# A change to a kernel

A Trainium2 kernel in raw Bass. Each change is traced through the code before it is run; then its result is given, and at the end why.

## The inputs

The reference program's inputs, by name, type and shape:

~~~text
x: float32 [128, 32, 256]
itok_B_1_198: int32 [128]
itok_Bx257_0_4111: int32 [128, 257]
itok_B_37_3939: int32 [128]
L0_cond_weights: float32 [200, 32, 32]
L1_cond_Wq: float32 [256, 256]
L1_cond_Wk: float32 [128, 256]
L1_cond_Wv: float32 [128, 256]
L1_cond_Wo: float32 [256, 256]
L1_cond_q_norm_scale: float32 [32]
L1_cond_k_norm_scale: float32 [32]
L1_cond_k_blocks: float32 [4112, 4, 16, 32]
L1_cond_v_blocks: float32 [4112, 4, 16, 32]
~~~

## The kernel

This version passes the check below. Parts that the changes do not touch are left out, as marked.

~~~python
import numpy as np
import concourse.bass as bass
from concourse import mybir
from contextlib import ExitStack
F32 = mybir.dt.float32
BF16 = mybir.dt.bfloat16
I32 = mybir.dt.int32
ALU = mybir.AluOpType
ACT = mybir.ActivationFunctionType
AX = mybir.AxisListType
P = 128
B, T, D = 128, 32, 256
H, G, HD = 8, 4, 32
H2 = H // G
HALF = HD // 2
BLOCK, WINDOW = 16, 128
# ... lines 17 to 22 left out
BW = G * BLOCK * HD
TOK = G * HD
TPS = P // T
NT = B // TPS
NG = NT // 2
NS = 2 * NT
SLOTS = 11
PADDED = 16
BACK = WINDOW // BLOCK
WR = 3
KEYS = SLOTS * BLOCK
CH = KEYS // 2
OFFS = BLOCK // 2
NW = WR * B
ORDER = (2, 0, 1)
SKIP = 65536.0
# ... lines 39 to 67 left out
        "seq_in_tile": (p[:, None] % TPS == np.arange(TPS)[None, :]),
# ... lines 69 to 77 left out
def build(nc, at, x, cond, table, kv_lens, l0_w, wq, wk, wv, wo, q_scale, k_scale, k_blocks, v_blocks, consts, out):
    with ExitStack() as ctx:
        def sb(name, cols, dt=F32):
            return ctx.enter_context(nc.sbuf_tensor(name, [P, cols], dt))
        def sem(name):
            return ctx.enter_context(nc.semaphore(name))
        l0_rows = nc.dram_tensor("l0_rows", (B, T * HD), F32, kind="Internal").ap()
        new_rows = nc.dram_tensor("new_rows", (NW * BLOCK, 2 * TOK), F32, kind="Internal").ap()
        upd = [nc.dram_tensor(n, (NW, BW), F32, kind="Internal").ap() for n in ("updated_k", "updated_v")]
        X = sb("x_res", NT * D)
        Q = sb("q_rows", NT * D)
        CST = sb("consts", consts.shape[1])
        WO_T = sb("wo_t", H2 * D)
        WQ_T = sb("wq_t", 2 * D)[:, :]
        RSTD_Q = sb("rstd_q", NT * H)
        ROWS = sb("rows", NW)[:, :]
        small = sb("small", 600)
        ints = sb("ints", 120, I32)
        ARENA = sb("arena", 31744)
        def c(name, a=0, b=None):
            s, n = at[name]
            return CST[:, s + a:s + (n if b is None else b)]
# ... lines 100 to 107 left out
        slot_no, blk = cut(SLOTS), cut(PADDED)
# ... lines 109 to 111 left out
        match, miss = cut(SLOTS), cut(SLOTS)
        ss, sd = cut(HD), cut(HD)
        row_of, row_shifted, lost, rep_row, bits = cut(WR * BLOCK), cut(WR * BLOCK), cut(WR * BLOCK), cut(WR), cut(4)
# ... lines 115 to 123 left out
        def region(s, n):
            return ARENA[:, s:s + n]
        BASE = [[region(4096 * j + 2048 * kv, BW) for kv in range(2)] for j in range(WR)]
        W_RAW = region(8192, 1536).rearrange("p (o d) -> p o d", d=D)
        TBL_I = ARENA[:, 9728:9728 + NBLK].bitcast(I32)
        TBL = region(9728 + NBLK, NBLK)
        ANG = [region(10242 + 512 * i, NT * HALF) for i in range(3)]
        R0 = 12288
        MERGE = [region(R0 + 4096 * j, BLOCK * 2 * TOK) for j in range(WR)]
        ROW = region(R0, NT * 2 * TOK).rearrange("p (j c) -> p j c", c=2 * TOK)
        A1 = R0 + 8192
        L0_W = region(A1, NT * HD).rearrange("p (j d) -> p j d", d=HD)
        W_DIAG = [region(A1 + 1024 + P * i, P) for i in range(8)]
        W_DIAG4 = [region(A1 + 1024 + 512 * i, 512).rearrange("p (j s d) -> p j s d", j=4, s=TPS) for i in range(2)]
        W_KV = region(A1 + 2048, 2 * D).rearrange("p (c n) -> p c n", c=2)
# ... lines 139 to 144 stand in the diff
        def spare(at_, n):
            return Q[:, T * HD + at_:T * HD + at_ + n]
        MATCHES = spare(0, SLOTS * NW)
        LATER = region(0, 5 * B)
        SAME_B = [ARENA[:, 640 + NW // 2 * i:640 + NW // 2 * (i + 1)].bitcast(BF16) for i in range(WR)]
        LATER_B = [ARENA[:, 1216 + NW // 2 * i:1216 + NW // 2 * (i + 1)].bitcast(BF16) for i in range(WR)]
        COVER_B = ARENA[:, 1792:1792 + WR * BLOCK // 2].bitcast(BF16)
        SAME = [region(2048 + NW * i, NW) for i in range(2)]
        SAME_W = [region(2816 + NW * i, NW) for i in range(2)]
        LHS = [sb(f"lhs{i}", P)[:, :] for i in range(2)]
        LHS_TOK = sb("lhs_tok", P)[:, :]
        KG = [region(8192, BW), region(20480, BW)]
        VG = [region(10240, BW), region(22528, BW)]
        KT = [region(12288, BW), region(4096, BW)]
        V_LAID = [region(14336, BW), region(2048, BW)]
        PR = [region(4 * KEYS * i, 4 * KEYS).rearrange("p (u k) -> p u k", k=KEYS) for i in range(2)]
        PT = [region(16384 + 1024 * i, 1024) for i in range(4)]
        QT = [region(24576 + D * i, D) for i in range(2)]
# ... lines 163 to 169 stand in the diff
        REPEAT = ARENA[:, 31072:31136].bitcast(BF16)
        NMAX = [region(31136 + 4 * i, 4) for i in range(8)]
        SUMS = [region(31168 + 4 * i, 4) for i in range(8)]
        PS = [ctx.enter_context(nc.psum_tensor(f"bank{i}", [P, 512], F32)) for i in range(8)]
        S_PS = [PS[rg] for rg in range(TPS)]
        O_PS = [PS[2 * c_ + 1][:, 2 * KEYS:2 * KEYS + 128] for c_ in range(2)]
        P_PS, Y_PS = PS[4:6], PS[7][:, 0:D]
        consts_in, ints_in, wkv_in, wq_in, wo_in, gain_in, l0_got, l0_kept, l0_first_in, l0_in = (sem(n) for n in (
# ... lines 178 to 180 left out
        dve_step = sem("dve_step")
        spread_rhs, spread_ps, diag_set, rows_ps, rows_set = (sem(n) for n in (
            "spread_rhs", "spread_ps", "diag_set", "rows_ps", "rows_set"))
        cover_set, over_ps, lhs_tok_set, row_ps, row_set = (sem(n) for n in (
            "cover_set", "over_ps", "lhs_tok_set", "row_ps", "row_set"))
        base_set, lhs_set, idx_ps, idx_set = (sem(n) for n in (
            "base_set", "lhs_set", "idx_ps", "idx_set"))
        turned, kept_w, angles, sines, cosines, gains, tables_q, tables_k = (sem(n) for n in (
            "turned", "kept_w", "angles", "sines", "cosines", "gains", "tables_q", "tables_k"))
        l0_w_set, w_diag_set, l0_done, x1_kept, x1_turned, x1t_set, kv_done, kv_kept = (sem(n) for n in (
            "l0_w_set", "w_diag_set", "l0_done", "x1_kept", "x1_turned", "x1t_set", "kv_done", "kv_kept"))
        k_squared, k_summed, k_root, k_inverted, k_scaled, rows_filled, rows_out = (sem(n) for n in (
            "k_squared", "k_summed", "k_root", "k_inverted", "k_scaled", "rows_filled", "rows_out"))
        q_done, q_kept = (sem(n) for n in ("q_done", "q_kept"))
        base_in = [sem(f"base_in{j}") for j in range(WR)]
        rows_back = [[sem(f"{kv}_back{j}") for j in range(WR)] for kv in "kv"]
        laid = sem("laid")
        upd_k_stored, upd_v_stored = ([sem(f"upd_{kv}_stored{j}") for j in range(WR)] for kv in "kv")
        q_squared, q_summed, q_root, q_rstd = (sem(n) for n in ("q_squared", "q_summed", "q_root", "q_rstd"))
        k_in = [sem(f"k_in{i}") for i in range(2)]
        v_in = [sem(f"v_in{i}") for i in range(2)]
        kt_set, v_laid, q_scaled, qt_set, lower_set, mask_set, repeat_set = (sem(n) for n in (
            "kt_set", "v_laid", "q_scaled", "qt_set", "lower_set", "mask_set", "repeat_set"))
        scored, lowest, probs, p_turned, p_kept = (sem(n) for n in (
            "scored", "lowest", "probs", "p_turned", "p_kept"))
        v_spread = [[sem(f"v_spread{i}{b2}") for b2 in range(2)] for i in range(2)]
        inverted, summed_o, divided, at_set, y_done, y_set = (sem(n) for n in (
            "inverted", "summed_o", "divided", "at_set", "y_done", "y_set"))
# ... lines 209 to 217 stand in the diff
                     qk_gain[:, g0 + g:g0 + g + HALF].unsqueeze(1).to_broadcast([P, NT, HALF]))
                    for tab, half, trig, g in ((cos_tab, 0, cos, 0), (cos_tab, 1, cos, HALF),
                                               (sin_tab, 0, sin, HD + HALF), (sin_tab, 1, sin, 0))]
        def keys_of_chunk(n):
            a, b = KEY_CHUNKS[n]
            return ROW[:, a:b, 0:TOK]
        def chunk_flat(buf, n):
            a, b = KEY_CHUNKS[n]
            return buf[:, 0:(b - a) * TOK].rearrange("p (j c) -> p j c", c=TOK)
        def chunk_of(buf, n):
            a, b = KEY_CHUNKS[n]
            return buf[:, 0:(b - a) * TOK].rearrange("p (j g d) -> p j g d", g=G, d=HD)
# ... lines 230 to 236 left out
        def _(sp):
# ... lines 238 to 243 left out
            sp.dma_start(qk_gain[:, 0:HD], q_scale.rearrange("(o d) -> o d", o=1).to_broadcast([P, HD])).then_inc(gain_in, 16)
            sp.dma_start(qk_gain[:, 2 * HD:3 * HD], k_scale.rearrange("(o d) -> o d", o=1).to_broadcast([P, HD])).then_inc(gain_in, 16)
            sp.wait_ge(l0_got, 16)
            sp.dma_start(l0_rows, Q[:, 0:T * HD]).then_inc(l0_kept, 16)
# ... lines 248 to 261 left out
            sp.wait_ge(rows_out, 16 * NT)
            for j in ORDER:
                sp.dma_start(*read_back(j, 0)).then_inc(rows_back[0][j], 16)
# ... lines 265 to 268 left out
            def spread(g, p):
                sp.wait_ge(v_laid, 2 * g + 2)
                if not isinstance(g, int) or g >= 2:
                    sp.wait_ge(summed_o, 4 * g - 4)
                for b2 in range(2):
                    for rg in range(TPS):
                        first = T * rg + PADDED * b2
                        to = 1024 * b2 + 2 * P * rg
                        sp.dma_start(VR[p][0:CH, to:to + 2 * P], V_LAID[p][first:first + SLOTS, :]).then_inc(v_spread[p][b2], 16)
            def store(n, b2):
                sp.wait_ge(y_set, n + 1)
                sp.dma_start(out_tiles[bass.ds(n, 1)].rearrange("o p t -> p (o t)"), Y[b2]).then_inc(y_sent[b2], 16)
# ... lines 281 to 290 left out
            for b2 in range(2):
                sp.wait_ge(y_sent[b2], 16 * NG)
        @block.gpsimd
        def _(pool):
# ... lines 295 to 300 left out
            def add_eye(n):
                if n == 1:
                    pool.wait_ge(l0_in, 16)
                pool.tensor_tensor(L0_W[:, 8 * n:8 * n + 8, :], L0_W[:, 8 * n:8 * n + 8, :],
                                   c("eye_t").unsqueeze(1).to_broadcast([P, 8, HD]), ALU.add).then_inc(l0_w_set, 1)
                pool.wait_ge(l0_w_set, n + 1)
            def w_diag(q):
                if q >= 2:
                    pool.wait_ge(l0_done, 4 * (q - 1))
                wide = [P, 4, TPS, HD]
                pool.tensor_tensor(W_DIAG4[q % 2], L0_W[:, 4 * q:4 * q + 4, :].unsqueeze(2).to_broadcast(wide),
                                   c("same_quadrant").rearrange("p (s d) -> p s d", s=TPS).unsqueeze(1).to_broadcast(wide),
                                   ALU.mult).then_inc(w_diag_set, 1)
            def get_base(j):
                for kv, cache in enumerate((k_blocks, v_blocks)):
# ... lines 316 to 344 stand in the diff
                                        bounds_check=CACHE - 1, oob_is_err=False).then_inc(got[g % 2], 16)
            keys, values = (KG, k_in, k_blocks, upd[0]), (VG, v_in, v_blocks, upd[1])
            def gather_new(g, buf, got, new):
                pool.wait_ge(got[g % 2], 32 * (g // 2) + 16)
                pool.indirect_dma_start(buf[g % 2], None, new,
                                        bass.IndirectOffsetOnAxis(idx_upd[:, g:g + 1], 0),
                                        bounds_check=NW - 1, oob_is_err=False).then_inc(got[g % 2], 16)
            def scale_q(n):
                pool.tensor_tensor(QS[n % 2].rearrange("p (h d) -> p h d", d=HD),
                                   q3[:, n, :].rearrange("p (h d) -> p h d", d=HD),
                                   RSTD_Q[:, H * n:H * (n + 1)].unsqueeze(2).to_broadcast([P, H, HD]),
                                   ALU.mult).then_inc(q_scaled, 1)
            def mask(n):
# ... lines 358 to 361 left out
                pool.tensor_scalar(LOWER, c("neg_dist"), lo[:, n:n + 1], 0.0, ALU.add, ALU.max).then_inc(lower_set, 1)
                pool.tensor_scalar(UPPER, c("dist"), hi[:, n:n + 1], 0.0, ALU.subtract, ALU.max).then_inc(lower_set, 1)
                pool.wait_ge(lower_set, 2 * n + 2)
                pool.tensor_tensor(MASK[n % 2], UPPER, LOWER, ALU.add).then_inc(mask_set, 1)
            pool.wait_ge(q_rstd, 1)
# ... lines 367 to 371 left out
            pool.wait_ge(upd_k_stored[ORDER[0]], 16)
# ... lines 373 to 376 left out
            pool.wait_ge(upd_v_stored[ORDER[0]], 16)
            gather_cache(0, *values[:3])
            gather_cache(1, *keys[:3])
            gather_cache(1, *values[:3])
            for j in range(WR):
                pool.wait_ge(upd_v_stored[j], 16)
            gather_new(0, VG, v_in, upd[1])
            gather_new(1, KG, k_in, upd[0])
            gather_new(1, VG, v_in, upd[1])
            for n in range(NT - 2):
                g = n // 2 + 2
                if n % 2 == 0 and g < NG:
                    pool.wait_ge(kt_set, n + 2)
                    gather_cache(g, *keys[:3])
                    pool.wait_ge(v_laid, n + 2)
                    gather_cache(g, *values[:3])
                if n % 2 == 1 and g < NG:
# ... lines 394 to 400 stand in the diff
        def _(dve):
            steps = [0]
            def link(ins):
                steps[0] += 1
                ins.then_inc(dve_step, 1)
                dve.wait_ge(dve_step, steps[0])
            dve.wait_ge(ints_in, 32)
            link(dve.tensor_scalar(a_i, kv_i, 4, None, ALU.arith_shift_right))
            dve.tensor_copy(kv_f, kv_i).then_inc(dve_step, 1)
            dve.tensor_copy(TBL, TBL_I).then_inc(dve_step, 1)
            steps[0] += 2
            link(dve.tensor_copy(a_f, a_i))
            dve.wait_ge(consts_in, 16)
            dve.tensor_scalar(by_tile[:, 0:NT], c("in_tile"), kv_f, None, ALU.mult).then_inc(spread_rhs, 1)
            dve.tensor_scalar(by_tile[:, NT:2 * NT], c("in_tile"), a_f, None, ALU.mult).then_inc(spread_rhs, 1)
# ... lines 416 to 419 left out
            for s in range(SLOTS):
                dve.scalar_tensor_tensor(MATCHES[:, NBLK * s:NBLK * (s + 1)], c("column"), slot_no[:, s:s + 1], TBL,
                                         ALU.is_equal, ALU.mult, accum_out=blk[:, s:s + 1]).then_inc(dve_step, 1)
            steps[0] += SLOTS
            dve.wait_ge(dve_step, steps[0])
            for j in range(WR):
                dve.tensor_scalar(DIAG[:, B * j:B * (j + 1)], c("ident"), blk[:, BACK + j:BACK + j + 1], None,
                                  ALU.mult).then_inc(diag_set, 1)
            dve.tensor_copy(base_idx, blk[:, BACK:BACK + WR]).then_inc(base_set, 1)
# ... lines 429 to 444 left out
            for k in range(4):
                dve.tensor_scalar(bits_i[:, k:k + 1], kv_i, k, 1, ALU.arith_shift_right, ALU.bitwise_and).then_inc(dve_step, 1)
            later = LATER.rearrange("p (n b) -> p n b", b=B)
            b_row = c("b_row").unsqueeze(1)
            dve.tensor_scalar(later[:, 0:2, :], b_row.to_broadcast([P, 2, B]), c("p"), None, ALU.is_le).then_inc(dve_step, 1)
            dve.tensor_scalar(later[:, 2:5, :], b_row.to_broadcast([P, 3, B]), c("p"), None, ALU.is_lt).then_inc(dve_step, 1)
            steps[0] += 6
            dve.tensor_scalar(COVER_B[:, 0:BLOCK], c("off"), r_f, None, ALU.is_ge).then_inc(cover_set, 1)
            dve.memset(COVER_B[:, BLOCK:2 * BLOCK], 1.0).then_inc(cover_set, 1)
            dve.tensor_scalar(COVER_B[:, 2 * BLOCK:], c("off"), r_f, None, ALU.is_lt).then_inc(cover_set, 1)
            dve.wait_ge(dve_step, steps[0])
            dve.tensor_copy(bits, bits_i).then_inc(dve_step, 1)
            steps[0] += 1
            dve.wait_ge(rows_set, 1)
            for j in range(WR):
                own = blk[:, BACK + j:BACK + j + 1]
                dve.tensor_scalar(SAME_B[j], ROWS, own, None, ALU.is_equal).then_inc(cover_set, 1)
                dve.scalar_tensor_tensor(LATER_B[j], ROWS, own, LATER[:, B * (WR - 1 - j):B * (2 * WR - 1 - j)],
                                         ALU.is_equal, ALU.mult).then_inc(cover_set, 1)
            dve.wait_ge(cover_set, 3 + 2 * WR)
            for j in range(WR):
                dve.tensor_tensor_reduce(out=SAME_W[j % 2], in0=SAME_B[j], in1=c("writer"), scale=1.0, scalar=0.0,
                                         op0=ALU.mult, op1=ALU.max, accum_out=match[:, BACK + j:BACK + j + 1]).then_inc(dve_step, 1)
                steps[0] += 1
                dve.wait_ge(dve_step, steps[0])
            link(dve.tensor_scalar(rep_row, match[:, BACK:], -1.0, float(BLOCK), ALU.add, ALU.mult))
            dve.wait_ge(gain_in, 32)
            link(dve.tensor_scalar(qk_gain[:, 0:HD], qk_gain[:, 0:HD], 1.0, -SCALE, ALU.add, ALU.mult))
            link(dve.tensor_scalar(qk_gain[:, HD:2 * HD], qk_gain[:, 0:HD], -1.0, None, ALU.mult))
            link(dve.tensor_scalar(qk_gain[:, 2 * HD:3 * HD], qk_gain[:, 2 * HD:3 * HD], 1.0, None, ALU.add))
            dve.tensor_scalar(qk_gain[:, 3 * HD:4 * HD], qk_gain[:, 2 * HD:3 * HD], -1.0, None, ALU.mult).then_inc(gains, 1)
            dve.wait_ge(sines, 2)
            link(dve.tensor_tensor(a2, a2, a2, ALU.mult))
            dve.tensor_scalar(a2, a2, -2.0, 1.0, ALU.mult, ALU.add).then_inc(cosines, 1)
            dve.wait_ge(cosines, 1)
            for part in table_parts(COS_K, SIN_K, 2 * HD):
# ... lines 481 to 515 stand in the diff
                ta, tb = chunk_of(TA, n), chunk_of(TB, n)
                roots = slice(G * a, G * b)
                dve.wait_ge(kv_kept, b)
                dve.tensor_tensor(ta, k4, COS_K[:, a:b, :].unsqueeze(2).to_broadcast([P, b - a, G, HD]),
                                  ALU.mult).then_inc(dve_step, 1)
                for half in range(2):
                    dve.tensor_tensor(tb[:, :, :, HALF * half:HALF * (half + 1)],
                                      k4[:, :, :, HALF * (1 - half):HALF * (2 - half)],
                                      SIN_K[:, a:b, HALF * half:HALF * (half + 1)].unsqueeze(2)
                                      .to_broadcast([P, b - a, G, HALF]), ALU.mult).then_inc(dve_step, 1)
                steps[0] += 3
                dve.wait_ge(k_squared, n + 1)
                dve.tensor_reduce(SS_K[:, roots], SQ[:, 0:(b - a) * TOK].rearrange("p (h d) -> p h d", d=HD), AX.X,
                                  ALU.add).then_inc(k_summed, 1)
                dve.wait_ge(dve_step, steps[0])
                dve.tensor_tensor(ta, ta, tb, ALU.add).then_inc(dve_step, 1)
                steps[0] += 1
                dve.wait_ge(k_root, n + 1)
                dve.reciprocal(SD_K[:, roots], SD_K[:, roots]).then_inc(k_inverted, 1)
                dve.wait_ge(k_inverted, n + 1)
                dve.wait_ge(dve_step, steps[0])
                dve.tensor_tensor(k4, ta, SD_K[:, roots].rearrange("p (j g) -> p j g", g=G)
# ... lines 538 to 545 stand in the diff
            dve.tensor_copy(idx_cache, PS[6][:, 0:NG]).then_inc(idx_set, 1)
            dve.tensor_copy(idx_upd, PS[6][:, NG:2 * NG]).then_inc(idx_set, 1)
            def turn_q(n, b2):
                dve.wait_ge(q_scaled, n + 1)
# ... lines 550 to 572 stand in the diff
                dve.wait_ge(base_in[j], 32)
                dve.wait_ge(rows_back[kv][j], 16)
                covered = PS[7][:, BLOCK * j:BLOCK * (j + 1)].bitcast(I32).unsqueeze(1).unsqueeze(3).to_broadcast(wide)
                dve.copy_predicated(BASE[j][kv].rearrange("p (g o d) -> p g o d", g=G, o=BLOCK), covered,
                                    MERGE[j].rearrange("p (o c) -> p o c", o=BLOCK)[:, :, TOK * kv:TOK * (kv + 1)]
                                    .rearrange("p o (g d) -> p g o d", g=G)).then_inc(laid, 1)
            for n in range(Q_FIRST):
                rotate_q(n)
            for i in range(WR):
                lay_back(i)
# ... lines 583 to 590 stand in the diff
            def turn(buf, turned, got, done, g, p, half):
                dve.wait_ge(got[p], 16 * (g - p) + 32)
# ... lines 593 to 598 stand in the diff
                for r in range(2):
                    ins = dve.tensor_reduce(NMAX[m][:, 2 * r:2 * r + 2],
                                            S_PS[2 * c_ + r][:, 0:2 * KEYS].rearrange("p (y k) -> p y k", k=KEYS), AX.X, ALU.min)
                ins.then_inc(lowest, 1)
            def invert(j, m):
                dve.wait_ge(probs, j + 1)
                dve.reciprocal(SUMS[m], SUMS[m]).then_inc(inverted, 1)
            def divide(j, m):
                dve.wait_ge(inverted, j + 1)
                dve.wait_ge(summed_o, j + 1)
                c_, n2 = m % 2, m // 2 % 2
                to = ON[n2].rearrange("p (y r d) -> p y r d", y=2, d=HD)[:, :, 2 * c_:2 * c_ + 2, :]
                by = SUMS[m].rearrange("p (r y) -> p y r", y=2).unsqueeze(3).to_broadcast([P, 2, 2, HD])
                dve.tensor_tensor(to, O_PS[c_].rearrange("p (y r d) -> p y r d", y=2, d=HD), by, ALU.mult).then_inc(divided, 1)
            def turn_o(n, b2):
                dve.wait_ge(divided, 2 * n + 2)
                dve.transpose(AT[b2].rearrange("p (u t) -> p u t", t=T),
                              ON[b2].rearrange("p (u d) -> p u d", d=HD)).then_inc(at_set, 1)
            def add_res(n, b2, sent):
                dve.wait_ge(y_done, n + 1)
                if sent is not None:
                    dve.wait_ge(y_sent[b2], sent)
                dve.tensor_tensor(Y[b2], Y_PS, X[:, bass.ds(D * n, D)], ALU.add).then_inc(y_set, 1)
            def stage(n, m, i):
                b2, p, loop = m % 2, m // 2 % 2, not isinstance(n, int)
                new, more = loop or n < NT, loop or n + 2 < NT
                g = 2 * i + p
                for c_ in range(2):
                    j, m8 = 2 * n + c_, (2 * m + c_) % 8
                    if more and c_ == 0:
                        turn(KG, KT, k_in, kt_set, g + 1, 1 - p, b2)
                    if loop or 2 <= j < NS + 2:
                        invert(j - 2, (m8 - 2) % 8)
                    if new:
                        lowest_of(j, m8)
                    if loop or 4 <= j < NS + 4:
                        divide(j - 4, (m8 - 4) % 8)
                    if c_ == 0 and (loop or n + 1 < NT):
                        turn_q(n + 1, 1 - b2)
                    if c_ == 1 and (loop or 2 <= n < NT + 2):
                        turn_o(n - 2, b2)
# ... lines 640 to 649 stand in the diff
            for n in range(NT - 4, NT + 3):
                stage(n, n % 4, n // 4)
        @block.scalar
        def _(act):
            act.wait_ge(rows_ps, 1)
            act.activation(ROWS, PS[7][:, 0:NW], ACT.Copy).then_inc(rows_set, 1)
            for half in range(2):
                act.wait_ge(turned, half + 1)
                act.activation(W_KV[:, half, :], PS[half][:, 0:D], ACT.Copy).then_inc(kept_w, 1)
            act.wait_ge(angles, 1)
            act.activation(ANG[1], ANG[0], ACT.Sin).then_inc(sines, 1)
            act.activation(ANG[2], ANG[0], ACT.Sin, scale=0.5).then_inc(sines, 1)
            def keep_x1(j):
                act.wait_ge(l0_done, j + 1)
                act.activation(x3[:, j, :], PS[j % 2][:, 0:D], ACT.Copy).then_inc(x1_kept, 1)
            def keep_x1t(j):
                act.wait_ge(x1_turned, j + 1)
                act.activation(XT[j], PS[2 + j % 2][:, 0:D], ACT.Copy).then_inc(x1t_set, 1)
            def keep_kv(j):
                act.wait_ge(kv_done, j + 1)
                act.activation(ROW[:, j, :], PS[4 + j % 2][:, 0:D], ACT.Copy).then_inc(kv_kept, 1)
            def square_keys(n):
                if n:
                    act.wait_ge(k_summed, n)
                act.wait_ge(kv_kept, KEY_CHUNKS[n][1])
                act.activation(chunk_flat(SQ, n), keys_of_chunk(n), ACT.Square).then_inc(k_squared, 1)
            def root_keys(n):
                roots = slice(G * KEY_CHUNKS[n][0], G * KEY_CHUNKS[n][1])
                act.wait_ge(k_summed, n + 1)
                act.activation(SD_K[:, roots], SS_K[:, roots], ACT.Sqrt, bias=c("eps"), scale=1.0 / HD).then_inc(k_root, 1)
            keep_x1(0)
            for j in range(NT):
                if j == 2:
                    fill = new_rows.rearrange("(n r) c -> n (r c)", r=BLOCK // 2)
                    act.dma_start(fill, k_blocks.rearrange("n g o d -> n (g o d)")[0:fill.shape[0], :]).then_inc(rows_filled, 16)
                keep_x1t(j)
                if j + 1 < NT:
# ... lines 687 to 693 stand in the diff
                for n, (square_at, root_at) in enumerate(KEY_STEPS):
                    if j == square_at:
                        square_keys(n)
                    if j == root_at:
                        root_keys(n)
            keep_kv(NT - 1)
            root_keys(KC - 2)
            square_keys(KC - 1)
            def keep_q(j):
# ... lines 703 to 729 stand in the diff
            def exps(j, m):
                c_ = m % 2
                act.wait_ge(lowest, j + 1)
                for r in range(2):
                    if r == 1 and (not isinstance(j, int) or j >= 4):
                        act.wait_ge(divided, j - 3)
                    for y in range(2):
                        u = 2 * r + y
                        ins = act.activation(PR[c_][:, u, :], S_PS[2 * c_ + r][:, KEYS * y:KEYS * (y + 1)], ACT.Exp,
                                             bias=NMAX[m][:, u:u + 1], scale=-1.0, accum_out=SUMS[m][:, u:u + 1])
                ins.then_inc(probs, 1)
            def keep_p(j, m):
                act.wait_ge(p_turned, j + 1)
# ... lines 743 to 764 stand in the diff
                stage(j, j, j // 4)
            with act.Fori(1, NT // 4 - 1) as i:
                for m in range(8):
                    stage(8 * i + m, m, 2 * i + m // 4)
            for j in range(NS - 8, NS + 1):
                stage(j, j % 8, j // 4)
        @block.tensor
        def _(pe):
# ... lines 773 to 775 left out
            pe.matmul(PS[6][:, 0:2 * NT], c("token_of_seq"), by_tile, start=True, stop=True).then_inc(spread_ps, 1)
            pe.wait_ge(diag_set, WR)
            pe.matmul(PS[7][:, 0:NW], c("ones"), DIAG[:, 0:NW], start=True, stop=True).then_inc(rows_ps, 1)
# ... lines 779 to 783 left out
            def layer0(j):
# ... lines 785 to 788 left out
                pe.matmul(PS[j % 2][:, 0:D], W_DIAG[j % 8], x3[:, j, :], start=True, stop=True).then_inc(l0_done, 1)
# ... lines 790 to 809 left out
            def count_writers():
                pe.wait_ge(cover_set, 3 + 2 * WR)
# ... lines 812 to 817 left out
                ins.then_inc(over_ps, 1)
            def spread_rows():
                pe.wait_ge(lhs_tok_set, 1)
                pe.matmul(PS[6][:, 128:128 + NT], LHS_TOK, c("in_tile"), start=True, stop=True).then_inc(row_ps, 1)
            def spread_pages():
                pe.wait_ge(lhs_set, 1)
                pe.wait_ge(row_set, 1)
                for i in range(2):
                    ins = pe.matmul(PS[6][:, NG * i:NG * (i + 1)], LHS[i], c("in_group"), start=True, stop=True)
                ins.then_inc(idx_ps, 1)
            pe.wait_ge(kept_w, 2)
            layer0(0)
            for j in range(NT):
                pe.wait_ge(x1_kept, j + 1)
                for half in range(2):
                    ins = pe.transpose(PS[2 + j % 2][:, P * half:P * (half + 1)], x3[:, j, P * half:P * (half + 1)], ident)
                ins.then_inc(x1_turned, 1)
                if j + 1 < NT:
# ... lines 836 to 846 stand in the diff
            for j in range(NT):
                if j < 4:
                    pe.wait_ge(kv_kept, NT)
                else:
                    pe.wait_ge(q_kept, j - 3)
                for half in range(2):
                    ins = pe.matmul(PS[2 + j % 4][:, 0:D], XT[j][:, P * half:P * (half + 1)],
                                    WQ_T[:, D * half:D * (half + 1)], start=(half == 0), stop=(half == 1))
                ins.then_inc(q_done, 1)
            def keys_of(buf, g, b2):
                return buf[:, 512 * g:512 * (g + 1)].rearrange("p (c k) -> p c k", c=2)[:, :, P * b2:P * b2 + CH]
            def score(j, m):
                c_, n2, p = m % 2, m // 2 % 2, m // 4 % 2
# ... lines 860 to 876 left out
            def turn_p(j, m):
                for u in range(4):
                    for ch in range(2):
                        for x in range(2):
                            at_ = 64 * (2 * u + ch)
# ... lines 882 to 885 left out
            def attend(m):
                c_, n2, p = m % 2, m // 2 % 2, m // 4 % 2
                for r in range(2):
                    for y in range(2):
                        for ch in range(2):
                            for x in range(2):
                                at_ = 512 * x + 64 * (2 * (2 * r + y) + ch)
# ... lines 893 to 905 left out
            def stage(j, m, n, i):
                loop = not isinstance(j, int)
# ... lines 908 to 911 left out
                if loop or 4 <= j < NS + 4:
                    pe.wait_ge(p_kept, j - 3)
                    if m % 2 == 0:
                        pe.wait_ge(v_spread[1 - m // 4][m // 2 % 2], 64 * (i + m // 4))
# ... lines 916 to 954 left out
~~~

## The check

Each version is built for the chip and then run in the instruction-level simulator with its race detector on. The run must end, and the outputs must be finite and agree with the reference within bounds. A version can fail by a data race, a semaphore race, a deadlock, NaN or inf, wrong values, a read of memory that it has not written, or a refusal by the build. The simulator fills memory that was never written with NaN and refuses most reads of bytes that still belong to an earlier tile.

## Change 1, to the kernel above

~~~diff
--- before.py
+++ after.py
@@ -139,6 +139,7 @@
         XT = [Q[:, D * j:D * (j + 1)] for j in range(NT)]
         SQ, TA, TB = (region(24576 + 1024 * i, 1024) for i in range(3))
         DIAG = SQ[:, 0:512]
+        TA_LATE, TB_LATE = region(28672, 512), region(29696, 512)
         TABS = [region(27648 + 1024 * i, NT * HD).rearrange("p (j d) -> p j d", d=HD) for i in range(4)]
         COS_Q, SIN_Q, COS_K, SIN_K = TABS
         SS_K, SD_K = RSTD_Q[:, 0:NT * G], RSTD_Q[:, NT * G:2 * NT * G]
@@ -163,7 +164,7 @@
         VR = [region(6144, BW), region(25088, BW)]
         ON = [region(27136 + D * i, D) for i in range(2)]
         AT = [region(27648 + D * i, D) for i in range(2)]
-        Y = [region(28160 + D * i, D) for i in range(2)]
+        Y = [region(1408 + D * i, D) for i in range(2)]
         QS = [region(30208 + D * i, D) for i in range(2)]
         MASK = [ARENA[:, 30720 + 88 * i:30720 + 88 * (i + 1)].bitcast(BF16) for i in range(2)]
         LOWER, UPPER = region(30896, KEYS), region(31200, KEYS)
@@ -209,9 +210,14 @@
         y_sent = [sem(f"y_sent{i}") for i in range(2)]
         KEY_CHUNKS = ((0, 8), (8, 16), (16, 24), (24, 28), (28, NT))
         KC = len(KEY_CHUNKS)
-        KEY_STEPS = ((9, 18), (19, 25), (26, 30), (31, None))
-        QC, QN = 8, NT // 8
-        Q_FIRST = 5
+        KEY_STEPS = ((9, 12), (17, 24), (25, 28), (29, None))
+        Q_PARTS = tuple((j, j + 4) for j in range(0, 24, 4)) + tuple((j, j + 2) for j in range(24, NT, 2))
+        Q_FIRST, Q_AHEAD, QC = 4, 6, len(Q_PARTS)
+        def q_part(j):
+            return next(n for n, (a, b) in enumerate(Q_PARTS) if a <= j < b)
+        def q_buffers(n):
+            a, b = Q_PARTS[n]
+            return [buf[:, 0:D * (b - a)] for buf in ((SQ, TA, TB) if n < Q_AHEAD else (WQ_T, TA_LATE, TB_LATE))]
         def table_parts(cos_tab, sin_tab, g0):
             sin, cos = (a.rearrange("p (j f) -> p j f", f=HALF) for a in (ANG[1], ANG[2]))
             return [(tab[:, :, HALF * half:HALF * (half + 1)], trig,
@@ -316,29 +322,33 @@
                     pool.indirect_dma_start(BASE[j][kv], None, cache.rearrange("n g o d -> n (g o d)"),
                                             bass.IndirectOffsetOnAxis(base_idx[:, j:j + 1], 0),
                                             bounds_check=CACHE - 1, oob_is_err=False).then_inc(base_in[j], 16)
-            def put_rows(n):
-                pool.wait_ge(k_scaled, n + 1)
-                for j in range(*KEY_CHUNKS[n]):
+            def put_rows(a, b):
+                for j in range(a, b):
+                    for n in range(KC):
+                        if j == KEY_CHUNKS[n][0]:
+                            pool.wait_ge(k_scaled, n + 1)
                     pool.indirect_dma_start(new_rows, bass.IndirectOffsetOnAxis(row_idx[:, j:j + 1], 0), ROW[:, j, :], None,
                                             bounds_check=NW * BLOCK - 1, oob_is_err=False).then_inc(rows_out, 16)
             for q in range(8):
                 if q % 2 == 0:
                     add_eye(q // 2)
                 w_diag(q)
-                if q == 5:
-                    pool.wait_ge(lhs_set, 1)
+                if q == 4:
+                    pool.wait_ge(base_set, 1)
                     pool.wait_ge(kept_w, 4)
                     pool.wait_ge(tables_k, 4)
                     pool.wait_ge(tables_q, 4)
-                    pool.wait_ge(lhs_tok_set, 1)
                     get_base(ORDER[0])
+                    get_base(1)
+                if q == 5:
+                    pool.wait_ge(row_set, 1)
+                    pool.wait_ge(rows_filled, 16)
+                    put_rows(0, 3)
                 if q == 6:
-                    get_base(ORDER[1])
-                    get_base(ORDER[2])
-            pool.wait_ge(row_set, 1)
-            pool.wait_ge(rows_filled, 16)
-            for n in range(KC):
-                put_rows(n)
+                    put_rows(3, 7)
+            pool.wait_ge(lhs_set, 1)
+            get_base(0)
+            put_rows(7, NT)
             def gather_cache(g, buf, got, cache):
                 pool.indirect_dma_start(buf[g % 2], None, cache.rearrange("n g o d -> n (g o d)"),
                                         bass.IndirectOffsetOnAxis(idx_cache[:, g:g + 1], 0),
@@ -394,7 +404,7 @@
                     gather_new(g, KG, k_in, upd[0])
                     gather_new(g, VG, v_in, upd[1])
                 pool.wait_ge(qt_set, n + 1)
-                pool.wait_ge(q_rstd, (n + 2) // QN + 1)
+                pool.wait_ge(q_rstd, q_part(n + 2) + 1)
                 scale_q(n + 2)
                 mask(n + 2)
         @block.vector
@@ -481,35 +491,6 @@
                 dve.tensor_tensor(*part, ALU.mult).then_inc(tables_k, 1)
             for part in table_parts(COS_Q, SIN_Q, 0):
                 dve.tensor_tensor(*part, ALU.mult).then_inc(tables_q, 1)
-            for s in range(BACK):
-                same = SAME[s % 2]
-                link(dve.tensor_scalar(same, ROWS, blk[:, s:s + 1], None, ALU.is_equal))
-                dve.tensor_tensor_reduce(out=SAME_W[s % 2], in0=same, in1=c("writer"), scale=1.0, scalar=0.0,
-                                         op0=ALU.mult, op1=ALU.max, accum_out=match[:, s:s + 1]).then_inc(dve_step, 1)
-                steps[0] += 1
-            dve.wait_ge(dve_step, steps[0])
-            link(dve.tensor_scalar(miss, match, 0.0, SKIP, ALU.is_gt, ALU.mult))
-            link(dve.tensor_tensor(blk[:, 0:SLOTS], blk[:, 0:SLOTS], miss, ALU.add))
-            lhs = [a.rearrange("p (s k) -> p s k", k=PADDED) for a in LHS]
-            place = c("seq_of_slot").unsqueeze(2).to_broadcast([P, 8, PADDED])
-            link(dve.tensor_tensor(lhs[0], blk.unsqueeze(1).to_broadcast([P, 8, PADDED]), place, ALU.mult))
-            link(dve.tensor_scalar(miss, match, 0.0, SKIP, ALU.is_equal, ALU.mult))
-            link(dve.scalar_tensor_tensor(blk[:, 0:SLOTS], match, -1.0, miss, ALU.add, ALU.add))
-            dve.tensor_tensor(lhs[1], blk.unsqueeze(1).to_broadcast([P, 8, PADDED]), place, ALU.mult).then_inc(lhs_set, 1)
-            per_off = [P, WR, BLOCK]
-            dve.wait_ge(over_ps, 1)
-            dve.tensor_tensor(row_of.rearrange("p (j o) -> p j o", o=BLOCK), c("off").unsqueeze(1).to_broadcast(per_off),
-                              rep_row.unsqueeze(2).to_broadcast(per_off), ALU.add).then_inc(dve_step, 1)
-            steps[0] += 1
-            link(dve.tensor_scalar(lost, PS[6][:, 64:64 + WR * BLOCK], 0.0, SKIP, ALU.is_gt, ALU.mult))
-            link(dve.tensor_tensor(row_of, row_of, lost, ALU.add))
-            for by, wide, bit, at_, to in ((8, 39, 3, row_of, row_shifted), (4, 35, 2, row_shifted, row_of),
-                                           (2, 33, 1, row_of, row_shifted), (1, T, 0, row_shifted, row_of)):
-                link(dve.tensor_tensor(lost[:, 0:wide], at_[:, by:by + wide], at_[:, 0:wide], ALU.subtract))
-                link(dve.scalar_tensor_tensor(to[:, 0:wide], lost[:, 0:wide], bits[:, bit:bit + 1], at_[:, 0:wide],
-                                              ALU.mult, ALU.add))
-            dve.tensor_tensor(LHS_TOK.rearrange("p (s t) -> p s t", t=T), row_of[:, 0:T].unsqueeze(1).to_broadcast([P, TPS, T]),
-                              c("seq_in_tile").unsqueeze(2).to_broadcast([P, TPS, T]), ALU.mult).then_inc(lhs_tok_set, 1)
             def rope_keys(n):
                 a, b = KEY_CHUNKS[n]
                 k4 = keys_of_chunk(n).rearrange("p j (g d) -> p j g d", d=HD)
@@ -538,8 +519,37 @@
                                   .unsqueeze(3).to_broadcast([P, b - a, G, HD]), ALU.mult).then_inc(k_scaled, 1)
                 dve.wait_ge(k_scaled, n + 1)
             rope_keys(0)
+            per_off = [P, WR, BLOCK]
+            dve.wait_ge(over_ps, 1)
+            dve.tensor_tensor(row_of.rearrange("p (j o) -> p j o", o=BLOCK), c("off").unsqueeze(1).to_broadcast(per_off),
+                              rep_row.unsqueeze(2).to_broadcast(per_off), ALU.add).then_inc(dve_step, 1)
+            steps[0] += 1
+            link(dve.tensor_scalar(lost, PS[6][:, 64:64 + WR * BLOCK], 0.0, SKIP, ALU.is_gt, ALU.mult))
+            link(dve.tensor_tensor(row_of, row_of, lost, ALU.add))
+            for by, wide, bit, at_, to in ((8, 39, 3, row_of, row_shifted), (4, 35, 2, row_shifted, row_of),
+                                           (2, 33, 1, row_of, row_shifted), (1, T, 0, row_shifted, row_of)):
+                link(dve.tensor_tensor(lost[:, 0:wide], at_[:, by:by + wide], at_[:, 0:wide], ALU.subtract))
+                link(dve.scalar_tensor_tensor(to[:, 0:wide], lost[:, 0:wide], bits[:, bit:bit + 1], at_[:, 0:wide],
+                                              ALU.mult, ALU.add))
+            dve.tensor_tensor(LHS_TOK.rearrange("p (s t) -> p s t", t=T), row_of[:, 0:T].unsqueeze(1).to_broadcast([P, TPS, T]),
+                              c("seq_in_tile").unsqueeze(2).to_broadcast([P, TPS, T]), ALU.mult).then_inc(lhs_tok_set, 1)
             dve.wait_ge(row_ps, 1)
             dve.tensor_copy(row_idx, PS[6][:, 128:128 + NT]).then_inc(row_set, 1)
+            for s in range(BACK):
+                same = SAME[s % 2]
+                link(dve.tensor_scalar(same, ROWS, blk[:, s:s + 1], None, ALU.is_equal))
+                dve.tensor_tensor_reduce(out=SAME_W[s % 2], in0=same, in1=c("writer"), scale=1.0, scalar=0.0,
+                                         op0=ALU.mult, op1=ALU.max, accum_out=match[:, s:s + 1]).then_inc(dve_step, 1)
+                steps[0] += 1
+            dve.wait_ge(dve_step, steps[0])
+            link(dve.tensor_scalar(miss, match, 0.0, SKIP, ALU.is_gt, ALU.mult))
+            link(dve.tensor_tensor(blk[:, 0:SLOTS], blk[:, 0:SLOTS], miss, ALU.add))
+            lhs = [a.rearrange("p (s k) -> p s k", k=PADDED) for a in LHS]
+            place = c("seq_of_slot").unsqueeze(2).to_broadcast([P, 8, PADDED])
+            link(dve.tensor_tensor(lhs[0], blk.unsqueeze(1).to_broadcast([P, 8, PADDED]), place, ALU.mult))
+            link(dve.tensor_scalar(miss, match, 0.0, SKIP, ALU.is_equal, ALU.mult))
+            link(dve.scalar_tensor_tensor(blk[:, 0:SLOTS], match, -1.0, miss, ALU.add, ALU.add))
+            dve.tensor_tensor(lhs[1], blk.unsqueeze(1).to_broadcast([P, 8, PADDED]), place, ALU.mult).then_inc(lhs_set, 1)
             for n in range(1, KC):
                 rope_keys(n)
             dve.wait_ge(idx_ps, 1)
@@ -550,23 +560,25 @@
                 dve.transpose(QT[b2].rearrange("p (h t) -> p h t", t=T),
                               QS[b2].rearrange("p (h d) -> p h d", d=HD)).then_inc(qt_set, 1)
             def rotate_q(n):
-                tiles = slice(QN * n, QN * (n + 1))
+                a, b = Q_PARTS[n]
+                tiles, j = slice(a, b), b - a
+                sq, ta, tb = q_buffers(n)
                 qt = q3[:, tiles, :].rearrange("p j (h d) -> p j h d", d=HD)
-                ta, tb = (a.rearrange("p (j h d) -> p j h d", j=QN, h=H) for a in (TA, TB))
-                wide = [P, QN, H, HD]
+                ta, tb = (buf.rearrange("p (j h d) -> p j h d", j=j, h=H) for buf in (ta, tb))
+                wide = [P, j, H, HD]
                 dve.wait_ge(q_squared, n + 1)
-                dve.tensor_reduce(ss, SQ.rearrange("p (h d) -> p h d", d=HD), AX.X, ALU.add).then_inc(q_summed, 1)
+                dve.tensor_reduce(ss[:, 0:H * j], sq.rearrange("p (h d) -> p h d", d=HD), AX.X, ALU.add).then_inc(q_summed, 1)
                 dve.tensor_tensor(ta, qt, COS_Q[:, tiles, :].unsqueeze(2).to_broadcast(wide), ALU.mult).then_inc(dve_step, 1)
                 for half in range(2):
                     dve.tensor_tensor(tb[:, :, :, HALF * half:HALF * (half + 1)],
                                       qt[:, :, :, HALF * (1 - half):HALF * (2 - half)],
-                                      SIN_Q[:, tiles, HALF * half:HALF * (half + 1)].unsqueeze(2).to_broadcast([P, QN, H, HALF]),
+                                      SIN_Q[:, tiles, HALF * half:HALF * (half + 1)].unsqueeze(2).to_broadcast([P, j, H, HALF]),
                                       ALU.mult).then_inc(dve_step, 1)
                 steps[0] += 3
                 dve.wait_ge(dve_step, steps[0])
                 link(dve.tensor_tensor(qt, ta, tb, ALU.add))
                 dve.wait_ge(q_root, n + 1)
-                dve.reciprocal(RSTD_Q[:, QN * H * n:QN * H * (n + 1)], sd).then_inc(q_rstd, 1)
+                dve.reciprocal(RSTD_Q[:, H * a:H * b], sd[:, 0:H * j]).then_inc(q_rstd, 1)
             def lay_back(i):
                 kv, j = LAYS[i]
                 wide = [P, G, BLOCK, HD]
@@ -583,8 +595,7 @@
             rotate_q(Q_FIRST)
             for i in range(WR, 2 * WR):
                 lay_back(i)
-            for n in range(Q_FIRST + 1, QC):
-                rotate_q(n)
+            rotate_q(Q_FIRST + 1)
             dve.tensor_copy(REPEAT.rearrange("p (r t) -> p r t", t=T),
                             c("eye_t").unsqueeze(1).to_broadcast([P, P // T, T])).then_inc(repeat_set, 1)
             turn_q(0, 0)
@@ -593,6 +604,13 @@
                 cols = slice(BW // 2 * half, BW // 2 * (half + 1))
                 dve.transpose(turned[p][:, cols].rearrange("p (g k o) -> p g o k", g=G, o=OFFS),
                               buf[p][:, cols].rearrange("p (g o d) -> p g o d", g=G, d=HD)).then_inc(done, 1)
+            def lay_v(g, p, half):
+                dve.wait_ge(v_in[p], 16 * (g - p) + 32)
+                if not isinstance(g, int) or g >= 2:
+                    for b2 in range(2):
+                        dve.wait_ge(v_spread[p][b2], 32 * (g - p))
+                dve.tensor_copy(V_LAID[p].rearrange("p (o c g d) -> p c o g d", o=OFFS, c=2, d=HD)[:, half, :, :, :],
+                               VG[p].rearrange("p (g o d) -> p o g d", g=G, d=HD)[:, OFFS * half:OFFS * (half + 1), :, :]).then_inc(v_laid, 1)
             def lowest_of(j, m):
                 c_ = m % 2
                 dve.wait_ge(scored, j + 1)
@@ -640,10 +658,15 @@
                     if c_ == 1 and (loop or 3 <= n):
                         sent = 16 * (g - 2 if b2 == 0 else g - 1)
                         add_res(n - 3, 1 - b2, sent if loop or n >= 5 else None)
+                    if not loop and 1 <= n <= 2:
+                        lay_v(n - 1, n - 1, c_)
+                    elif b2 == 1 and (loop or n + 1 < NT):
+                        lay_v(g + 1, 1 - p, c_)
             for half in range(2):
                 turn(KG, KT, k_in, kt_set, 0, 0, half)
             for n in range(4):
                 stage(n, n, 0)
+                rotate_q(Q_AHEAD + n)
             with dve.Fori(1, NT // 4 - 1) as i:
                 for m in range(4):
                     stage(4 * i + m, m, i)
@@ -687,7 +710,7 @@
                     keep_x1(j + 1)
                 if j:
                     keep_kv(j - 1)
-                if j == 8:
+                if j == 6:
                     for o in range(2):
                         act.wait_ge(turned, 3 + o)
                         act.activation(*((WO_T[:, :], PS[7][:, :]), (WQ_T, PS[6][:, :]))[o], ACT.Copy).then_inc(kept_w, 1)
@@ -703,27 +726,31 @@
                 act.wait_ge(q_done, j + 1)
                 act.activation(Q[:, D * j:D * (j + 1)], PS[2 + j % 4][:, 0:D], ACT.Copy).then_inc(q_kept, 1)
             def root_q(n):
+                a, b = Q_PARTS[n]
                 act.wait_ge(q_summed, n + 1)
-                act.activation(sd, ss, ACT.Sqrt, bias=c("eps"), scale=1.0 / HD).then_inc(q_root, 1)
+                act.activation(sd[:, 0:H * (b - a)], ss[:, 0:H * (b - a)], ACT.Sqrt, bias=c("eps"), scale=1.0 / HD).then_inc(q_root, 1)
             def square_q(n):
-                act.wait_ge(q_kept, QN * n + QN)
-                act.activation(SQ, Q[:, QN * D * n:QN * D * (n + 1)], ACT.Square).then_inc(q_squared, 1)
-            for j in range(QN):
-                keep_q(j)
-            root_keys(KC - 1)
-            square_q(0)
-            for n in range(1, QC):
-                for j in range(QN * n, QN * (n + 1)):
+                a, b = Q_PARTS[n]
+                act.wait_ge(q_kept, b)
+                if n:
+                    act.wait_ge(q_summed, n)
+                act.activation(q_buffers(n)[0], Q[:, D * a:D * b], ACT.Square).then_inc(q_squared, 1)
+            for n in range(Q_AHEAD):
+                for j in range(*Q_PARTS[n]):
                     keep_q(j)
-                root_q(n - 1)
-                if n >= 2:
-                    act.wait_ge(q_rstd, n - 1)
-                square_q(n)
-                if n == Q_FIRST:
-                    act.wait_ge(rows_out, 16 * NT)
+                if n == 0:
+                    root_keys(KC - 1)
+                else:
+                    root_q(n - 1)
+                if n == Q_FIRST + 1:
+                    act.wait_ge(rows_back[0][ORDER[1]], 16)
                     for j in ORDER:
                         act.dma_start(*read_back(j, 1)).then_inc(rows_back[1][j], 16)
-            root_q(QC - 1)
+                square_q(n)
+            for j in range(Q_PARTS[Q_AHEAD][0], NT):
+                keep_q(j)
+            root_q(Q_AHEAD - 1)
+            square_q(Q_AHEAD)
             for i, j in enumerate(ORDER):
                 act.wait_ge(laid, WR + i + 1)
                 act.dma_start(upd[1][P * j:P * (j + 1), :], BASE[j][1]).then_inc(upd_v_stored[j], 16)
@@ -743,22 +770,15 @@
                 for x in range(2):
                     ins = act.activation(PT[m % 4][0:CH, 512 * x:512 * (x + 1)], P_PS[x][0:CH, :], ACT.Copy)
                 ins.then_inc(p_kept, 1)
-            def lay_v(g, p, half):
-                act.wait_ge(v_in[p], 16 * (g - p) + 32)
-                if not isinstance(g, int) or g >= 2:
-                    for b2 in range(2):
-                        act.wait_ge(v_spread[p][b2], 32 * (g - p))
-                act.activation(V_LAID[p].rearrange("p (o c g d) -> p c o g d", o=OFFS, c=2, d=HD)[:, half, :, :, :],
-                               VG[p].rearrange("p (g o d) -> p o g d", g=G, d=HD)[:, OFFS * half:OFFS * (half + 1), :, :],
-                               ACT.Copy).then_inc(v_laid, 1)
             def stage(j, m, g):
                 loop = not isinstance(j, int)
                 if loop or j < NS:
                     exps(j, m)
-                    if not loop and g == 0 and m < 2:
-                        lay_v(0, 0, m)
-                    if m % 4 >= 2 and (loop or g + 1 < NG):
-                        lay_v(g + 1, 1 - m // 4, m % 2)
+                if not loop and j % 2 == 1 and j // 2 + Q_AHEAD < QC:
+                    n = j // 2 + Q_AHEAD
+                    root_q(n)
+                    if n + 1 < QC:
+                        square_q(n + 1)
                 if loop or 1 <= j:
                     keep_p(j - 1, (m - 1) % 8)
             for j in range(8):
@@ -836,11 +856,11 @@
                     layer0(j + 1)
                 if j:
                     project_kv(j - 1)
-                if j == 7:
+                if j == 5:
                     other_weights()
-                if j == 11:
+                if j == 8:
                     count_writers()
-                if j == 16:
+                if j == 15:
                     spread_rows()
             project_kv(NT - 1)
             spread_pages()
~~~

### Trace

1. The hunks, in order.
   - `TA_LATE` (28672..29184) and `TB_LATE` (29696..30208) are new. `Y` moves to 1408..1920.
   - Key steps are retimed. Q is rotated in ten parts: six of 4 tiles, then four of 2 tiles. `q_part` and `q_buffers` are new.
   - `put_rows` takes tile ranges, and `get_base` for 2 and 1 moves up to `q == 4`. Base 0 comes after `lhs_set`.
   - The pool's `q_rstd` wait uses `q_part`.
   - On DVE, the row block and then the page matching move behind `rope_keys(0)`.
   - `rotate_q` takes variable sizes, and parts 6 to 9 move between DVE stages 0 to 3.
   - `lay_v` moves from ACT to DVE, which becomes the only source of `v_laid`.
   - ACT: the weight copy comes at j 6, and `square_q`, `root_q` and the read-back wait are reordered.
   - PE: `other_weights` at 5, `count_writers` at 8, `spread_rows` at 15.

2. Late buffers. Each of `TABS` is 1024 wide: `COS_Q` 27648, `SIN_Q` 28672, `COS_K` 29696, `SIN_K` 30720. `TA_LATE` covers `SIN_Q` tiles 0..15 and `TB_LATE` covers `COS_K` tiles 0..15. Late parts read Q tables from tile 24, at 28416 and 29440. `AT` ends at 28160, below both. `rope_keys` is over by then. No live table is overwritten.

3. `WQ_T` as a square buffer. `square_q(6)` follows `keep_q(31)`, which waited for `q_done` 32, so PE has finished reading the weights. Its 512 columns equal 2 tiles times 256.

4. `Y` at 1408 starts exactly where `PR[1]` ends (2 * 704) and ends below `V_LAID[1]` at 2048. The bytes belonged to `BASE[0][0]`. The first `add_res` is in DVE stage 3, behind scores that need the updated keys. No overlap in time appears.

5. Pool loop over `q`. At `q == 4` it needs `kept_w` 4, from PE j 5 and ACT j 6; `w_diag(4)` has already supplied tiles up to 19. At `q == 5` it needs `row_set`, from `spread_rows` at PE j 15. That needs `lhs_tok_set`, behind `rope_keys(0)`, whose root is at ACT j 12, and `over_ps` from PE j 8. All of these lie below tile 20, so there is no cycle. `put_rows(0, 3)` waits for `k_scaled` 1, and tiles 8, 16, 24 and 28 wait for 2, 3, 4 and 5.

6. Is `BASE[0]` gathered while `SAME` (2048..2816) and `SAME_W` are in use? `get_base(0)` follows `pool.wait_ge(lhs_set, 1)`, issued after the matching and after `over_ps`. That closes it. `BASE[2]` covers the angles and `W_RAW`, which the table and `kept_w` waits cover.

7. PE `count_writers` at j 8 writes banks 6 and 7. PE has waited for `x1_kept` 9, given by ACT in its iteration 7, after the weight copies of iteration 6. The Trainium skill states ScalarE's queue is strict FIFO, so the copies are ahead.

8. Could `score(1)` write banks 2 and 3 before ACT has read Q tiles 28 and 29 there? `turn_q(0, 0)` follows `rotate_q(5)`, which waits for `q_root` 6. `root_q(Q_AHEAD - 1)` is issued after `keep_q(31)`. The suspicion falls.

9. ACT's read-back waits for `rows_back[0][ORDER[1]]` at 16. SP issues that DMA only after `rows_out` reaches 512, so all row stores precede it.

10. Parts 6 to 9 across engines. DVE `rotate_q(6)` after stage 0 needs `q_squared` 7 (ACT, before its stages) and `q_root` 7 (ACT stage 1, after `exps(1)`, needing `lowest` 2). DVE stage 0 produces `lowest` 1 and 2. That exchange is live.

11. `v_laid`, first trips. ACT formerly ran `lay_v(0, 0, m)` in its stages 0 and 1, needing only `lowest` 1 and 2 from DVE stage 0. Now DVE calls it under `if not loop and 1 <= n <= 2`, or `elif b2 == 1 and ...`.
    - n = 0: b2 = 0, so neither branch runs. `v_laid` stays 0.
    - n = 1: `lay_v(0, 0, c_)` stands at the end of each `c_` pass.

    What stands before it in n = 1, `c_ = 0`? `turn`, `invert(0)`, `lowest_of(2)`, then `turn_q(n + 1, 1 - b2)`, which is `turn_q(2, 0)`. It begins with `dve.wait_ge(q_scaled, n + 1)`, a wait for 3.

12. Who supplies `q_scaled` 3? Only `scale_q` increments it, once per call. The pool loop starts at n = 0 and calls `scale_q(n + 2)`, so `scale_q(2)` is the third call; lines 367 to 371 are left out, but the loop's own numbering leaves only tiles 0 and 1 for them.
    In pool iteration n = 0, g = 2 < 16:
    - `pool.wait_ge(kt_set, n + 2)` needs 2. DVE gives it with the two `turn` halves before stage 0.
    - `pool.wait_ge(v_laid, n + 2)` needs 2. It stands before `scale_q(2)`.

    `v_laid` is 0. Its first increment is on DVE, behind `turn_q(2, 0)`, and the second is a pass later.

13. Is there an escape? ACT's `lay_v` and its calls are all removed, and the only `then_inc(v_laid, 1)` left in the printed code is in the DVE function. The pool's waits stand in its own stream ahead of `scale_q(2)`, and DVE's wait stands in its own stream ahead of `lay_v(0, 0, 0)`. Neither stream can step past its wait. The cycle is: pool holds for `v_laid` 2, DVE holds for `q_scaled` 3. It depends on no timing.

14. A look at what is reached earlier. DVE stage 0 needs `q_scaled` 2 for `turn_q(1)`, which the pool gives before its loop. `rotate_q(6)` passes by step 10. No earlier race was found in steps 2 to 9. The forecast is a hang early in attention, at DVE stage 1 against the pool's first loop trip, on every schedule.

Verdict before the run: it deadlocks (chance of passing: 3 in 100).

### Result

The version failed with a data race.

~~~text
RaceCondition: Single-core race (core 0)
READ(arena) without proper synchronization with prior op WRITE(arena) which is DVE instruction #68, but this READ is only synchronized with DVE instructions through #67.
Prior Instruction I-993 : DVE TensorTensor wait:S[cosines]>=1 out=[dt.float32@arena_set+29696:[[31744, 128], [32, 32], [1, 16]]] in=[dt.float32@arena_set+11266:[[31744, 128], [1, 512]], dt.float32@small_set+254:[[600, 128], [0, 32], [1, 16]]] op=AluOpType.mult  update:S[tables_k]++1
Current Instruction I-1002 : DVE TensorTensor wait:S[kv_kept]>=8 out=[dt.float32@arena_set+25600:[[31744, 128], [1, 1024]]] in=[dt.float32@arena_set+12288:[[31744, 128], [256, 8], [1, 128]], dt.float32@arena_set+29696:[[31744, 128], [32, 8], [0, 4], [1, 32]]] op=AluOpType.mult  update:S[dve_step]++1
~~~

## Trying a fix

The message names DVE I-993, the first `tables_k` product, which writes the first half-columns of `COS_K` at 29696 and is DVE instruction #68. I-1002, the first `tensor_tensor` of `rope_keys(0)`, reads `COS_K` there after waiting only for `kv_kept` 8. DVE's last wait on itself was `cosines` 1, which covers through #67. The page matching that stood between had `link` waits on later DVE instructions, and the change moved it behind `rope_keys(0)`. The repair must supply `tables_k` 4 before that call; this covers `SIN_K` as well. The Q tables are read only after later `link` waits. Independently, steps 11 to 13 hold: pool needs `v_laid` 2 before `scale_q(2)`, while `turn_q(2, 0)` precedes `lay_v(0, 0, 0)`. Group 0 can be laid in stage 0; the odd-stage branch already names group 1 at n = 1.

~~~diff
--- before.py
+++ after.py
@@ -519,4 +519,5 @@
                                   .unsqueeze(3).to_broadcast([P, b - a, G, HD]), ALU.mult).then_inc(k_scaled, 1)
                 dve.wait_ge(k_scaled, n + 1)
+            dve.wait_ge(tables_k, 4)
             rope_keys(0)
             per_off = [P, WR, BLOCK]
@@ -659,6 +660,6 @@
                         sent = 16 * (g - 2 if b2 == 0 else g - 1)
                         add_res(n - 3, 1 - b2, sent if loop or n >= 5 else None)
-                    if not loop and 1 <= n <= 2:
-                        lay_v(n - 1, n - 1, c_)
+                    if not loop and n == 0:
+                        lay_v(0, 0, c_)
                     elif b2 == 1 and (loop or n + 1 < NT):
                         lay_v(g + 1, 1 - p, c_)
~~~

Four table products each add one, so `tables_k` 4 is reachable and orders every K-table read. Stage 0 then gives `v_laid` 2 before DVE needs `q_scaled` 3; stages 1 and 3 lay groups 1 and 2, keeping the count in order. `V_LAID[0]` is free because the merges are done, and `v_in` reaches 32 before the pool loop. The main risk is a fault in left-out waits or early buffer reuse that the first race hid. Chance of passing: 81 in 100.

The patched version passed the check.

The run confirms both hunks together; neither was tested alone, no run showed the deadlock, and the patched version was not run on a chip. The `tables_k` wait gives the checker the order that it asks for; by the pages the result on a chip does not need it, so this hunk only quiets the check. The `lay_v` hunk changes the order of the program and breaks the cycle of steps 11 to 13. "`v_in` reaches 32 before the pool loop" is false: the gathers are only issued there, and `lay_v` waits. Stages 0 and 1 now wait for values of groups 0 and 1, one stage earlier. No other printed place needs mending.

## Why change 1 failed

The rule comes from the message: on DVE, program order is not accepted as synchronization; a wait or an explicit drain must cover the write. Before the change, the matching loop's `link(...)` waits on `dve_step` counted DVE instructions later than the table products and so ordered those too. The row block and its links left the gap as well.

The second fault, which the trace derived and no run reached, has its own rule: a wait must not stand ahead of the only code that leads to its increment when the other engine does the same.

Chip (not run): the Trainium skill, in "VectorE: DVE Perf Modes", says a same-engine read after write can be stale, but measured that one intervening DVE op removes it. Seven table products follow I-993, and at least four follow each K part, so by the pages no harm follows from the race.

On a chip. Only the checker objects to this; by the code and the pages no harm to the result on a chip follows (not run).

The trace in hindsight. No step visited the waits that left with the moved DVE blocks. Step 1 recorded that page matching moved "behind `rope_keys(0)`". Step 2 then checked the tables only for overwriting and closed with "No live table is overwritten", without asking what makes them complete before the first read. Step 14's "No earlier race was found" rested on that gap. Listing DVE's waits from `dve.wait_ge(cosines, 1)` to the `ta` multiply would have shown only `kv_kept`.

The deadlock of steps 11 to 13 follows from the printed code. It was not run, because the race stopped the check at `rope_keys(0)`, so step 14 was wrong to forecast it as the first failure. The patched version does not have it: group 0 is laid in stage 0, so `v_laid` reaches 2 before `turn_q(2, 0)`.

To carry over. When a block with completion waits is moved away from between a producer and a consumer on the same engine, list what those waits ordered incidentally, and check that each earlier write still has a wait before its first read.
